# PE filler matmuls on a zero tile, a two-slot rstd_t, and a reordered last convolution with new PSUM banks

A Trainium2 kernel in raw Bass, reviewed for correctness before it was run.

## The reference

~~~python
import numpy as np
import jax
import jax.numpy as jnp
def _softmax(x, axis=-1):
    return jax.nn.softmax(x, axis=axis)
def _gelu(x):
    return jax.nn.gelu(x, approximate=True)
def _silu(x):
    return jax.nn.silu(x)
def _sigmoid(x):
    return jax.nn.sigmoid(x)
def _layernorm(x, axis=-1, eps=1e-05):
    m = jnp.mean(x, axis=axis, keepdims=True)
    v = jnp.var(x, axis=axis, keepdims=True)
    return (x - m) / jnp.sqrt(v + eps)
def _scatter_add(tgt, idx, src, axis=0):
    return tgt.at[idx].add(src)
def _segment_sum(src, seg, n):
    return jax.ops.segment_sum(src, seg, n)
kernel_name = 'mk_metaformer_d1_conv_nchw256_r4_142b62'
def setup_inputs(seed: int=0):
    np.random.seed(seed)
    _w = jnp.asarray
    def _rec_inputs():
        import jax
        import jax.numpy as jnp
        _gk = jax.random.key(seed)
        x = -0.0003929 + 0.9999 * jax.random.normal(jax.random.fold_in(_gk, 1), (16, 64, 32, 32), jnp.float32)
        return x
    x = _rec_inputs()
    def _L0_conv_setup():
        import jax, jax.numpy as jnp
        import numpy as np
        from jax import lax
        DN = ('NCHW', 'OHWI', 'NCHW')
        key = jax.random.key(seed)
        k1, k2 = jax.random.split(key)
        N, C_IN, H, W, C_OUT, K = (16, 64, 32, 32, 64, 3)
        x = jax.random.normal(k1, (N, C_IN, H, W), dtype=jnp.float32)
        stdv = 1.0 / np.sqrt(C_IN * K * K)
        weight = jax.random.uniform(k2, (C_OUT, K, K, C_IN), dtype=jnp.float32, minval=-stdv, maxval=stdv)
        return {'x': x, 'weight': weight}
    _L0_conv_all = _L0_conv_setup()
    _L0_conv_in = {k: v for k, v in _L0_conv_all.items() if k in ('weight',)}
    del _L0_conv_all
    def _L0_ffn_setup():
        import math
        import jax, jax.numpy as jnp
        import numpy as np
        CAPACITY_FACTOR = 1.25
        TOP_K = 2
        LN_EPS = 1e-05
        def _layer_norm(x, gamma, beta):
            mu = jnp.mean(x, axis=-1, keepdims=True)
            var = jnp.var(x, axis=-1, keepdims=True)
            return (x - mu) * jax.lax.rsqrt(var + LN_EPS) * gamma + beta
        key = jax.random.key(seed)
        ks = jax.random.split(key, 4)
        B, S, D, F, E = (8, 1024, 64, 128, 8)
        x = jax.random.normal(ks[0], (B, S, D), dtype=jnp.float32)
        Wr = jax.random.normal(ks[1], (D, E), dtype=jnp.float32) / np.sqrt(D)
        br = jnp.zeros((E,), jnp.float32)
        W1 = jax.random.normal(ks[2], (E, D, F), dtype=jnp.float32) / np.sqrt(D)
        b1 = jnp.zeros((E, F), jnp.float32)
        W2 = jax.random.normal(ks[3], (E, F, D), dtype=jnp.float32) / np.sqrt(F)
        b2 = jnp.zeros((E, D), jnp.float32)
        gamma = jnp.ones((D,), jnp.float32)
        beta = jnp.zeros((D,), jnp.float32)
        return {'x': x, 'Wr': Wr, 'br': br, 'W1': W1, 'b1': b1, 'W2': W2, 'b2': b2, 'gamma': gamma, 'beta': beta}
    _L0_ffn_all = _L0_ffn_setup()
    _L0_ffn_in = {k: v for k, v in _L0_ffn_all.items() if k in ('Wr', 'br', 'W1', 'b1', 'W2', 'b2', 'gamma', 'beta')}
    del _L0_ffn_all
    return {'x': x, 'L0_conv_weight': _L0_conv_in['weight'], 'L0_ffn_Wr': _L0_ffn_in['Wr'], 'L0_ffn_br': _L0_ffn_in['br'], 'L0_ffn_W1': _L0_ffn_in['W1'], 'L0_ffn_b1': _L0_ffn_in['b1'], 'L0_ffn_W2': _L0_ffn_in['W2'], 'L0_ffn_b2': _L0_ffn_in['b2'], 'L0_ffn_gamma': _L0_ffn_in['gamma'], 'L0_ffn_beta': _L0_ffn_in['beta']}
def reference(x, L0_conv_weight, L0_ffn_Wr, L0_ffn_br, L0_ffn_W1, L0_ffn_b1, L0_ffn_W2, L0_ffn_b2, L0_ffn_gamma, L0_ffn_beta):
    import jax
    import jax.numpy as jnp
    def _L0_conv_ref(x, weight):
        import jax, jax.numpy as jnp
        import numpy as np
        from jax import lax
        DN = ('NCHW', 'OHWI', 'NCHW')
        xb = jnp.sign(x)
        wb = jnp.sign(weight)
        conv_sum = lax.conv_general_dilated(xb, wb, window_strides=(1, 1), padding=[(1, 1), (1, 1)], dimension_numbers=DN)
        xpad = jnp.pad(xb, ((0, 0), (0, 0), (0, 0), (1, 1)))
        xprod = xpad[..., :-2] * xpad[..., 1:-1] * xpad[..., 2:]
        wprod = jnp.prod(wb, axis=2)[:, :, None, :]
        conv_prod = lax.conv_general_dilated(xprod, wprod, window_strides=(1, 1), padding=[(1, 1), (0, 0)], dimension_numbers=DN)
        return 0.5 * (conv_sum - conv_prod)
    def _L0_ffn_ref(x, Wr, br, W1, b1, W2, b2, gamma, beta):
        import math
        import jax, jax.numpy as jnp
        import numpy as np
        CAPACITY_FACTOR = 1.25
        TOP_K = 2
        LN_EPS = 1e-05
        def _layer_norm(x, gamma, beta):
            mu = jnp.mean(x, axis=-1, keepdims=True)
            var = jnp.var(x, axis=-1, keepdims=True)
            return (x - mu) * jax.lax.rsqrt(var + LN_EPS) * gamma + beta
        B, S, D = x.shape
        E = Wr.shape[1]
        N = B * S
        K = TOP_K
        logits = jnp.mean(x, axis=1) @ Wr + br
        routing_weights = jax.nn.softmax(logits, axis=-1)
        capacity = float(math.ceil(N * CAPACITY_FACTOR / E))
        expected_loads = routing_weights.sum(axis=0) * (N / B)
        scale = jnp.where(expected_loads > capacity, capacity / expected_loads, 1.0)
        routing_weights = jax.nn.softmax(routing_weights * scale, axis=-1)
        rw_tok = jnp.broadcast_to(routing_weights[:, None, :], (B, S, E)).reshape(N, E)
        top_w, top_i = jax.lax.top_k(rw_tok, K)
        top_w = jax.nn.softmax(top_w, axis=-1)
        xf = x.reshape(N, D)
        h = jax.nn.gelu(jnp.einsum('nd,edf->enf', xf, W1) + b1[:, None, :], approximate=False)
        y = jnp.einsum('enf,efd->end', h, W2) + b2[:, None, :]
        w_dense = jnp.zeros((N, E), x.dtype).at[jnp.arange(N)[:, None], top_i].add(top_w)
        out = jnp.einsum('ne,end->nd', w_dense, y).reshape(B, S, D)
        out = _layer_norm(out + x, gamma, beta)
        return out
    def _gn(v, G=32, eps=1e-05):
        B_, C_, H_, W_ = v.shape
        g = v.reshape(B_, G, C_ // G, H_, W_)
        m = jnp.mean(g, axis=(2, 3, 4), keepdims=True)
        s = jnp.var(g, axis=(2, 3, 4), keepdims=True)
        return ((g - m) / jnp.sqrt(s + eps)).reshape(v.shape)
    def _ln_c(v, eps=1e-06):
        m = jnp.mean(v, axis=1, keepdims=True)
        s = jnp.var(v, axis=1, keepdims=True)
        return (v - m) / jnp.sqrt(s + eps)
    def _ln_t(v, eps=1e-05):
        m = jnp.mean(v, axis=-1, keepdims=True)
        s = jnp.var(v, axis=-1, keepdims=True)
        return (v - m) / jnp.sqrt(s + eps)
    def _to_tokens(v):
        B_, C_, H_, W_ = v.shape
        return v.reshape(B_, C_, H_ * W_).transpose(0, 2, 1)
    def _from_tokens(t, like):
        B_, C_, H_, W_ = like.shape
        return t.transpose(0, 2, 1).reshape(B_, C_, H_, W_)
    x = x + _L0_conv_ref(_ln_c(x), L0_conv_weight)
    t = _to_tokens(x)
    t = t + _L0_ffn_ref(_ln_t(t), L0_ffn_Wr, L0_ffn_br, L0_ffn_W1, L0_ffn_b1, L0_ffn_W2, L0_ffn_b2, L0_ffn_gamma, L0_ffn_beta)
    x = _from_tokens(t, x)
    return x
_drawn_inputs = setup_inputs
def setup_inputs(seed=0):
    import zlib
    import numpy as np
    out = dict(_drawn_inputs(seed))
    spreads = {'L0_ffn_br': (0.0, 0.1),
     'L0_ffn_b1': (0.0, 0.8),
     'L0_ffn_b2': (0.0, 0.8),
     'L0_ffn_gamma': (1.0, 0.6),
     'L0_ffn_beta': (0.0, 0.8)}
    factors = {'L0_ffn_Wr': 8.0}
    for name, (base, spread) in spreads.items():
        noise = np.random.default_rng([zlib.crc32(name.encode()), seed]).standard_normal(out[name].shape)
        drawn = base * np.exp(spread * noise) if base else spread * noise
        out[name] = jnp.asarray(drawn.astype(out[name].dtype))
    for name, factor in factors.items():
        out[name] = (out[name] * factor).astype(out[name].dtype)
    return out
~~~

## The kernel before

This version passed the check below.

Parts that the change does not touch are left out, as marked.

~~~python
from contextlib import ExitStack
import numpy as np
import concourse.bass as bass
from concourse import mybir
N_IMG, CH, H, W = 16, 64, 32, 32
TOK = H * W
PAIRS = N_IMG // 2
EXPERTS, FFN = 8, 128
HALF = TOK // 2
ROWS_HALF = H // 2
PW = W + 2
PADDED = (H + 2) * PW
REGIONS = 2 * PADDED
QUARTER = TOK // 4
EPS_LN = 1e-5
CAPACITY = float(-(-N_IMG * TOK * 5 // (4 * EXPERTS)))
RSTD_SCALE = 128.0
W1_SCALE = 64.0
C_CENTER, C_SUM, C_IOTA8, C_PART, C_EYE, C_ONES = 0, 128, 160, 168, 169, 185
C_LOAD = C_ONES + 128
C32 = C_LOAD + 16
C_NEGMEAN, C_SPREAD, C_ID16 = 0, 128, 640
C16 = C_ID16 + 64
GROUP = [(0,), (1, 2), (3, 4), (5, 6), (7,)]
GROUPS = len(GROUP)
WIDE = 2
GROUP += [(PAIRS + p,) for p in range(PAIRS)]
GROUP_OF = {n: g for g, members in enumerate(GROUP) for n in members}
EARLY = 4
WARM_UP = 7
MAGIC = float(0x5F3759DF)
NEWTON_STEPS = 12
ZERO_OF = [0, 1, 1, 1, 2, 2, 2, 2]
def constants():
    c = np.zeros((128, C32), np.float32)
    for b in (0, 64):
        c[b:b + 64, C_CENTER + b:C_CENTER + b + 64] = np.eye(64) - 1.0 / CH
        c[b:b + 64, C_SUM + b // 64] = 1.0 / CH
    c[:, C_IOTA8:C_IOTA8 + 8] = np.arange(8) - 8
# ... lines 40 to 42 left out
    c[:, C_LOAD:C_LOAD + 16] = TOK / CAPACITY
    d = np.zeros((128, C16), np.float16)
    for b in (0, 64):
        d[b:b + 64, C_NEGMEAN + b:C_NEGMEAN + b + 64] = -1.0 / CH
    for j in range(4):
        for b in (0, 1):
            for part in (0, 2):
                d[32 * j + part + b, C_SPREAD + 128 * j + 64 * b:C_SPREAD + 128 * j + 64 * b + 64] = 1 / RSTD_SCALE
    d[0:64, C_ID16:C_ID16 + 64] = np.eye(64)
    return c, d
def metaformer(nc, x, conv_w, Wr, br, W1, b1, W2, b2, gamma, beta, const32, const16, out):
    F32, F16, I32, F8 = mybir.dt.float32, mybir.dt.float16, mybir.dt.int32, mybir.dt.float8e4
    ALU, ACT, AX = mybir.AluOpType, mybir.ActivationFunctionType, mybir.AxisListType
    LO, HI = slice(0, 64), slice(64, 128)
    IMG = (LO, HI)
    x_pairs = x.rearrange("(q b) c h w -> q (b c) (h w)", b=2)
    out_pairs = out.rearrange("(q b) c h w -> q (b c) (h w)", b=2)
    with ExitStack() as ctx:
        def sb(name, shape, dt=F32):
            return ctx.enter_context(nc.sbuf_tensor(name, shape, dt))
        def sem(name):
            return ctx.enter_context(nc.semaphore(name))
        xs = sb("xs", [128, PAIRS, TOK])
        us = sb("us", [128, PAIRS, TOK])
        conv16 = sb("conv16", [128, PAIRS, TOK], F16)
        split = sb("split", [128, PAIRS, 2, TOK], F16)
        signs = sb("signs", [128, PAIRS, REGIONS], F8)
        stack = sb("stack", [128, 3, 2, REGIONS], F8)
        edge = sb("edge", [128, PADDED], F16)
        uh = sb("uh", [128, 2, TOK], F16)
        ul = sb("ul", [128, 2, TOK], F16)
        sq = sb("sq", [128, WIDE, TOK])
        hid = signs[:].rearrange("q p n -> q (p n)").bitcast(F32)[:, 0:4 * TOK]\
            .rearrange("q (k b n) -> q k b n", k=2, b=2)
        var_t = sb("var_t", [128, HALF])
        stat = sb("stat", [128, 4, 16, 2])
        rstd_s = sb("rstd_s", [128, 16, 32], F16)
        rstd_t = sb("rstd_t", [128, HALF], F16)
        c32 = sb("c32", [128, C32])
        c16 = sb("c16", [128, C16], F16)
        cw = sb("cw", [64, 3, 3, 64])
        cws = sb("cws", [64, 3, 3, 64], F16)
        cwp = sb("cwp", [64, 3, 64], F16)
        cwo = sb("cwo", [64, 2, 3, 2, 2, 64], F16)
        cwT = sb("cwT", [128, 2, 3, 2, 64], F16)
        w1f = sb("w1f", [128, EXPERTS, FFN])
        w1s = sb("w1s", [128, EXPERTS, 2, FFN], F16)
        w2f = sb("w2f", [128, EXPERTS, CH])
        w2m = sb("w2m", [128, EXPERTS])
# ... lines 92 to 110 left out
        diag = sb("diag", [N_IMG, 2, 2, N_IMG])
        picks = sb("picks", [128, 2, 2, N_IMG])
        offs = sb("offs", [1, 2, 32], I32)
        hot = sb("hot", [EXPERTS, 32])
        wden = sb("wden", [EXPERTS, 2, N_IMG])
        b1sel = sb("b1sel", [128, 32])
        b2sel = sb("b2sel", [128, PAIRS])
        ps = ctx.enter_context(nc.psum_tensor("ps", [128, 8, 512], F32))
        cen_ps = [ps[:, b:b + 2, :] for b in (0, 5, 0, 5) + (0,) * (PAIRS - 4)]
        conv_ps = ps[:, 2:4, :]
        var_ps = ps[:, 4, :]
        spread_ps = [ps[:, b:b + 2, :] for b in (5,) * (PAIRS - 3) + (0, 5, 0)]
        misc_ps = ps[:, 7, :]
        b1_ps = ps[:, 4, 0:32]
        b2_ps = ps[:, 7, 112:112 + PAIRS]
        hid_ps = (ps[:, 0:2, :], ps[:, 2:4, :])
        y_ps = ps[:, 5:7, :]
        spread2_ps = ps[:, 7, :]
        s_x0 = [sem(f"x_half_loaded{h}") for h in range(2)]
        s_x = [sem(f"x_loaded{p}") for p in range(PAIRS)]
        s_c32 = sem("const32_loaded")
# ... lines 132 to 135 left out
        s_zero = sem("zeroed")
        s_zero_v = sem("rstd_columns_zeroed")
        s_cw_sign = sem("conv_weight_signs")
        s_cw_prep = sem("conv_weight_steps")
# ... lines 140 to 147 left out
        s_sign = sem("signs_done")
        s_keep = sem("centred_kept")
        s_edge = sem("edge_products")
        s_prod0 = sem("first_products_done")
# ... lines 152 to 192 left out
        def _(sp):
# ... lines 194 to 198 left out
            def load_weights():
                for b in range(2):
                    sp.dma_start(w1f[IMG[b], :, :], W1.rearrange("e d f -> d e f")).then_inc(s_w1, 16)
                sp.dma_start(w2f[:], W2.rearrange("e f d -> f e d")).then_inc(s_w, 16)
                sp.dma_start(b1f[:], b1).then_inc(s_w, 16)
                sp.dma_start(b2f[:], b2).then_inc(s_w, 16)
                sp.dma_start(brs[:], br.rearrange("(o e) -> o e", o=1).broadcast_to([N_IMG, EXPERTS])).then_inc(s_w, 16)
                for b in range(2):
                    sp.dma_start(wr[IMG[b], :], Wr).then_inc(s_w, 16)
                    sp.dma_start(gam[IMG[b], :], gamma.rearrange("(d o) -> d o", o=1)).then_inc(s_w, 16)
                    sp.dma_start(bet[IMG[b], :], beta.rearrange("(d o) -> d o", o=1)).then_inc(s_w, 16)
            def stack_signs(p, b):
                shifted = signs[IMG[b], p, 1:PADDED].rearrange("q (o n) -> q o n", o=1)\
# ... lines 212 to 214 left out
            def stack_own(p, b, regions):
                at = slice(PADDED * regions[0], PADDED * (regions[-1] + 1))
                sp.dma_start(stack[IMG[b], p % 3, b, at], signs[IMG[b], p, at]).then_inc(s_stack[p % 3], 16)
            def stack_pair(p):
                if p == 0:
# ... lines 220 to 233 left out
            def split_pair(p):
                sp.wait_ge(s_ul, p + 1)
                for b in range(2):
                    sp.dma_start(split[IMG[b], p, b, :], uh[IMG[b], p % 2, :]).then_inc(s_split[p], 16)
                    sp.dma_start(split[IMG[1 - b], p, b, :], ul[IMG[b], p % 2, :]).then_inc(s_split[p], 16)
            for p in range(PAIRS):
                stack_pair(p)
# ... lines 241 to 260 left out
        def _(pe):
            def centre(p, h):
                if p == 0:
                    pe.wait_ge(s_x0[h], 16)
                elif h == 0:
                    pe.wait_ge(s_x[p], 16)
                if p == 0 and h == 0:
                    pe.wait_ge(s_c32, 16)
                if p >= 2 and h == 0:
                    pe.wait_ge(s_keep, p - 1 if p < 5 else p)
                nc.tensor.matmul(cen_ps[p][:, h, :], c32[:, C_CENTER:C_CENTER + 128],
                                 xs[:, p, h * HALF:(h + 1) * HALF], start=True, stop=True).then_inc(s_cen, 1)
            def turn_conv_weights():
                pe.wait_ge(s_cw_ord, 6)
                pe.wait_ge(s_c16c, 16)
                tr = misc_ps[:, 0:384].bitcast(F16).rearrange("q (n o) -> q n o", o=64)
                n = 0
                for b in range(2):
                    for r in range(3):
                        for h in range(2):
                            mm = nc.tensor.transpose(tr[:, n, :], cwo[:, b, r, h, :, :].rearrange("o t i -> o (t i)"),
                                                     c16[0:64, C_ID16:C_ID16 + 64])
                            n += 1
                mm.then_inc(s_cw_tr, 1)
            def convolve(p, halves=(0, 1)):
                if 0 in halves:
                    pe.wait_ge(s_stack[p % 3], 64 * (p // 3 + 1) + (32 if p % 3 == 0 else 0))
                if p == 0:
                    pe.wait_ge(s_cw_done, 1)
                for h in halves:
                    if p >= 1:
                        pe.wait_ge(s_xc, 2 * (p - 1) + h + 1)
                    for r in range(3):
                        for t in range(2):
                            for b in range(2):
                                rows = padded(stack[:, p % 3, b, t * PADDED:(t + 1) * PADDED])
                                at = ROWS_HALF * h + r
                                mm = nc.tensor.matmul(conv_ps[IMG[b], h, :], cwT[:, b, r, t, :],
                                                      rows[:, at:at + ROWS_HALF, t:t + W],
                                                      start=(r == 0 and t == 0), stop=(r == 2 and t == 1),
                                                      skip_group_check=True)
                    mm.then_inc(s_conv, 1)
            def centre_conv(p):
                for h in range(2):
                    pe.wait_ge(s_c16, 2 * p + h + 1)
                    mm = nc.tensor.matmul(conv_ps[:, h, :], c16[:, C_NEGMEAN:C_NEGMEAN + 128],
                                          conv16[:, p, h * HALF:(h + 1) * HALF], start=False, stop=True,
                                          skip_group_check=True)
                    mm.then_inc(s_cc, 1)
            def variances(g):
                pairs, slot = len(GROUP[g]), GROUP[g][0] % WIDE if len(GROUP[g]) == 1 else 0
                pe.wait_ge(s_sq, GROUP[g][-1] + 1 + (g == len(GROUP) - 1))
                if g >= 1:
                    pe.wait_ge(s_vt, g)
                run = pairs * QUARTER
                for j in range(4):
                    if pairs == 1:
                        runs = sq[:, slot, j * run:(j + 1) * run]
                    else:
                        runs = sq[:, 1 - j // 2, (j % 2) * run:(j % 2 + 1) * run]
                    mm = nc.tensor.matmul(var_ps[32 * j:32 * j + 32, 0:run], c32[:, C_SUM:C_SUM + 32],
                                          runs, start=True, stop=True)
                mm.then_inc(s_var, 1)
            def spread(p):
                g = GROUP_OF[p]
                if p == GROUP[g][0]:
                    pe.wait_ge(s_rt, g + 1)
                if p == 0:
                    pe.wait_ge(s_keep, 4)
                elif p < PAIRS - 3:
                    pe.wait_ge(s_u, p)
                elif p == PAIRS - 3:
                    pe.wait_ge(s_keep, PAIRS)
                else:
                    pe.wait_ge(s_u, p - 1)
                for h in range(2):
                    if len(GROUP[g]) == 1:
                        for j in range(2):
                            q = 2 * h + j
                            mm = nc.tensor.matmul(spread_ps[p][:, h, j * QUARTER:(j + 1) * QUARTER],
                                                  c16[:, C_SPREAD + 128 * q:C_SPREAD + 128 * (q + 1)],
                                                  rstd_t[:, 0:QUARTER], start=True, stop=True)
                    else:
                        q = 2 * (p - GROUP[g][0]) + h
                        mm = nc.tensor.matmul(spread_ps[p][:, h, :],
                                              c16[:, C_SPREAD + 128 * q:C_SPREAD + 128 * (q + 1)],
                                              rstd_t[:], start=True, stop=True)
                mm.then_inc(s_sp, 1)
            pe.wait_ge(s_zero_v, 1)
            blank = rstd_s[:].rearrange("q a c -> q (a c)")
            for i in range(WARM_UP):
                nc.tensor.matmul(var_ps, blank[:, 0:128], blank, start=True, stop=True)
            for p in range(2):
                centre(p, 0)
                centre(p, 1)
                if p == 0:
                    turn_conv_weights()
            centre(2, 0)
            centre(2, 1)
            for p in range(PAIRS - 1):
                convolve(p)
                if p + 3 < PAIRS:
                    centre(p + 3, 0)
                centre_conv(p)
                if p + 3 < PAIRS:
                    centre(p + 3, 1)
                if p >= 3:
                    spread(p - 3)
                if p >= 1 and p == GROUP[GROUP_OF[p - 1]][-1] + 1:
                    variances(GROUP_OF[p - 1])
            spread(PAIRS - 4)
            convolve(PAIRS - 1, (0,))
            variances(GROUPS - 2)
            convolve(PAIRS - 1, (1,))
            centre_conv(PAIRS - 1)
            spread(PAIRS - 3)
            spread(PAIRS - 2)
            variances(GROUPS - 1)
            spread(PAIRS - 1)
            pe.wait_ge(s_ublk, 3)
            nc.tensor.matmul(misc_ps[0:N_IMG, 0:8], ublk[:].rearrange("q b n -> q (b n)"), wr[:],
                             start=True, stop=True).then_inc(s_route_pe, 1)
            pe.wait_ge(s_route["weights1"], 1)
            nc.tensor.matmul(misc_ps[0:N_IMG, 8:16], c32[0:N_IMG, C_LOAD:C_LOAD + N_IMG], weight[:, 0, :],
                             start=True, stop=True).then_inc(s_route_pe, 1)
            pe.wait_ge(s_route["diagonals"], 2)
            nc.tensor.matmul(misc_ps[:, 16:80], c32[0:N_IMG, C_ONES:C_ONES + 128],
                             diag[:].rearrange("q a k n -> q (a k n)"), start=True, stop=True).then_inc(s_route_pe, 1)
            def chosen_b1():
                pe.wait_ge(s_route["hot"], 1)
                nc.tensor.matmul(b1_ps, b1f[:], hot[:], start=True, stop=True).then_inc(s_route_pe, 1)
            def chosen_b2():
                pe.wait_ge(s_route["dense"], 2)
                for b in range(2):
                    mm = nc.tensor.matmul(b2_ps[IMG[b], :], b2f[:], wden[:, 0, b * PAIRS:(b + 1) * PAIRS],
                                          start=True, stop=True)
                mm.then_inc(s_route_pe, 1)
            def up(p, k, b):
                u = 2 * (2 * p + k) + b
# ... lines 400 to 406 left out
                for h in range(2):
                    for part in range(2):
                        mm = nc.tensor.matmul(hid_ps[b][:, h, :], table[:, bass.ds(e + part * FFN, FFN)],
                                              split[:, p, b, h * HALF:(h + 1) * HALF],
                                              start=(part == 0), stop=(part == 1))
                mm.then_inc(s_up, 1)
            def down(p, k, halves=(0, 1)):
                if 0 in halves:
                    pe.wait_ge(s_gelu, 2 * (2 * p + k) + 2)
                    pe.wait_ge(s_w2s, 4 * p + 2 * k + 2)
                    if k == 0 and p >= 1:
                        pe.wait_ge(s_z, p)
                for h in halves:
                    for b in range(2):
                        mm = nc.tensor.matmul(y_ps[IMG[b], h, :], w2sel[:, k, b, p, :],
                                              hid[:, k, b, h * HALF:(h + 1) * HALF],
                                              start=(k == 0), stop=(k == 1), skip_group_check=True)
                    mm.then_inc(s_down, 1)
            def spread_out(p, h):
                if h == 0:
                    pe.wait_ge(s_rt, GROUPS + p + 1)
                if p == 0 and h == 0:
                    pe.wait_ge(s_route["biases"], 2)
                if 1 <= p + h and p < PAIRS - 1:
                    pe.wait_ge(s_zr, 2 * p + h)
                to = spread2_ps if p < PAIRS - 1 else ps[:, h, :]
                for j in range(2):
                    q = 2 * h + j
                    mm = nc.tensor.matmul(to[:, j * QUARTER:(j + 1) * QUARTER],
                                          c16[:, C_SPREAD + 128 * q:C_SPREAD + 128 * (q + 1)], rstd_t[:, 0:QUARTER],
                                          start=True, stop=True)
                mm.then_inc(s_sp2, 1)
            pe.wait_ge(s_w1l, 1)
            pe.wait_ge(s_route["offsets"], 1)
            chosen_b1()
            last = PAIRS - 1
            for p in range(PAIRS):
                up(p, 0, 0)
                up(p, 0, 1)
# ... lines 446 to 457 left out
                if 1 <= p < last:
                    variances(GROUPS + p - 1)
            down(last, 0, (0,))
            variances(GROUPS + last - 1)
            down(last, 0, (1,))
            down(last, 1)
            for p in range(last - 1, last + 1):
                if p == last:
                    variances(GROUPS + p)
                for h in range(2):
                    spread_out(p, h)
        @block.scalar
        def _(act):
            act.dma_start(c32[:], const32).then_inc(s_c32, 16)
            act.dma_start(cw[:], conv_w).then_inc(s_cw, 16)
            act.dma_start(c16[:], const16).then_inc(s_c16c, 16)
            act.wait_ge(s_cw, 16)
            nc.scalar.activation(cws[:], cw[:], ACT.Sign).then_inc(s_cw_sign, 1)
            def signs_of(p):
# ... lines 477 to 480 left out
                        act.wait_ge(s_cen, h + 1)
                        nc.scalar.activation(grid[:, h * ROWS_HALF:(h + 1) * ROWS_HALF, :],
                                             cen_ps[p][:, h, :].rearrange("q (r c) -> q r c", c=W), ACT.Sign,
                                             saturate=False).then_inc(s_sign0, 1)
                else:
                    act.wait_ge(s_cen, 2 * p + 2)
                    nc.scalar.activation(grid, cen_ps[p].rearrange("q h (r c) -> q (h r) c", c=W), ACT.Sign,
                                         saturate=False).then_inc(s_sign, 1)
                nc.scalar.activation(us[:, p, :], cen_ps[p].rearrange("q h n -> q (h n)"), ACT.Copy).then_inc(s_keep, 1)
            def keep_conv(p):
                for h in range(2):
                    act.wait_ge(s_conv, 2 * p + h + 1)
                    nc.scalar.activation(conv16[:, p, h * HALF:(h + 1) * HALF], conv_ps[:, h, :],
                                         ACT.Copy).then_inc(s_c16, 1)
            def square(n, h=None):
                if n < PAIRS:
                    act.wait_ge(s_xc, 2 * n + 2)
                else:
                    act.wait_ge(s_z, n - PAIRS + (h or 0) + 1)
                if n >= WIDE and not h:
                    act.wait_ge(s_var, GROUP_OF[n - WIDE] + 1)
                at = slice(0, TOK) if h is None else slice(h * HALF, (h + 1) * HALF)
                nc.scalar.activation(sq[:, n % WIDE, at], us[:, n % PAIRS, at], ACT.Square).then_inc(s_sq, 1)
            def token_high(p):
                act.wait_ge(s_u, p + 1)
                if p >= 2:
                    act.wait_ge(s_split[p - 2], 64)
                nc.scalar.activation(uh[:, p % 2, :], us[:, p, :], ACT.Copy).then_inc(s_uh, 1)
            for p in range(3):
                signs_of(p)
            for p in range(PAIRS):
                if p >= 1:
                    square(p - 1)
                keep_conv(p)
                if p + 3 < PAIRS:
                    signs_of(p + 3)
                if p == 3:
                    act.wait_ge(s_w1, 32)
                    nc.scalar.activation(w1s[:, :, 0, :], w1f[:], ACT.Copy, scale=W1_SCALE).then_inc(s_w1h, 1)
                if p >= PAIRS - 2:
                    token_high(p - (PAIRS - 2))
            square(PAIRS - 1)
            for p in range(2, EARLY):
                token_high(p)
            for n, (source, result) in enumerate(((logit[:, 0, :], expo[:, 0, :]), (logit[:, 1, :], expo[:, 1, :]),
                                                  (top8[:, 0:2], top_exp[:]))):
                if n < 2:
                    act.wait_ge(s_route[f"shift{n + 1}"], 1)
                else:
                    act.wait_ge(s_route["negated"], 1)
# ... lines 531 to 560 left out
        def _(pool):
# ... lines 562 to 599 left out
            for p in range(PAIRS):
                if p + 1 < PAIRS:
                    select_w2(p + 1)
                nc.gpsimd.tensor_tensor(out=xs[:, p, :], in0=xs[:, p, :], in1=conv16[:, p, :],
                                        op=ALU.add).then_inc(s_res, 1)
                if 1 <= p <= PAIRS - EARLY:
                    token_low(p + EARLY - 1)
            for n, p in enumerate((PAIRS - 3, PAIRS - 2)):
                pool.wait_ge(s_beta, n + 1)
                pool.wait_ge(s_res, p + 1)
                nc.gpsimd.tensor_tensor(out=xs[:, p, :], in0=us[:, p, :], in1=xs[:, p, :],
                                        op=ALU.add).then_inc(s_o_pool, 1)
        @block.vector
        def _(dve):
            nc.vector.memset(rstd_s[:], 0.0).then_inc(s_zero_v, 1)
            nc.vector.memset(ublk[:], 0.0).then_inc(s_ublk, 1)
            def edges(p):
                if p == 0:
                    dve.wait_ge(s_sign0, 2)
                else:
                    dve.wait_ge(s_sign, p)
                if p == 1:
                    dve.wait_ge(s_prod0, 1)
                elif p >= 2:
                    dve.wait_ge(s_prod, p - 1)
                nc.vector.tensor_tensor(out=edge[:, 1:PADDED - 1], in0=signs[:, p, 0:PADDED - 2],
                                        in1=signs[:, p, 2:PADDED], op=ALU.mult).then_inc(s_edge, 1)
            def order_conv_weights():
                dve.wait_ge(s_cw_sign, 1)
                nc.vector.tensor_tensor(out=cwp[:], in0=cws[:, :, 0, :], in1=cws[:, :, 1, :], op=ALU.mult).then_inc(s_cw_prep, 1)
                dve.wait_ge(s_cw_prep, 1)
                nc.vector.scalar_tensor_tensor(out=cwo[:, 0, :, 1, 0, :], in0=cwp[:], scalar=-0.5, in1=cws[:, :, 2, :],
                                               op0=ALU.mult, op1=ALU.mult).then_inc(s_cw_ord, 1)
                nc.vector.scalar_tensor_tensor(out=cwo[:, 1, :, 1, 1, :], in0=cwp[:], scalar=-0.5, in1=cws[:, :, 2, :],
                                               op0=ALU.mult, op1=ALU.mult).then_inc(s_cw_ord, 1)
                nc.vector.tensor_scalar(cwo[:, 0, :, 0, :, :], cws[:, :, 0:2, :], 0.5, None, ALU.mult).then_inc(s_cw_ord, 1)
                for t in range(2):
                    i = nc.vector.tensor_scalar(cwo[:, 1, :, 0, t, :], cws[:, :, 1 - t, :], 0.5, None, ALU.mult)
                    if t == 1:
                        i.then_inc(s_cw_ord, 1)
                nc.vector.tensor_scalar(cwo[:, 0, :, 1, 1, :], cws[:, :, 2, :], 0.5, None, ALU.mult).then_inc(s_cw_ord, 1)
                nc.vector.tensor_scalar(cwo[:, 1, :, 1, 0, :], cws[:, :, 2, :], 0.5, None, ALU.mult).then_inc(s_cw_ord, 1)
            def expert_weights():
                dve.wait_ge(s_w1h, 1)
                nc.vector.scalar_tensor_tensor(out=w1s[:, :, 1, :], in0=w1f[:], scalar=W1_SCALE, in1=w1s[:, :, 0, :],
                                               op0=ALU.mult, op1=ALU.subtract).then_inc(s_w1l, 1)
                dve.wait_ge(s_w, 16 * 10)
                nc.vector.tensor_reduce(w2m[:], w2f[:], AX.X, ALU.add).then_inc(s_w2c, 1)
                nc.vector.tensor_reduce(b2m[:], b2f[:], AX.X, ALU.add).then_inc(s_w2c, 1)
                dve.wait_ge(s_w2c, 2)
                mean = w2m[:].rearrange("q (e o) -> q e o", o=1).broadcast_to([128, EXPERTS, CH])
                nc.vector.scalar_tensor_tensor(out=w2f[:], in0=mean, scalar=-1.0 / CH, in1=w2f[:],
                                               op0=ALU.mult, op1=ALU.add).then_inc(s_w2c, 1)
                nc.vector.scalar_tensor_tensor(out=b2f[:], in0=b2m[:].broadcast_to([EXPERTS, CH]), scalar=-1.0 / CH,
                                               in1=b2f[:], op0=ALU.mult, op1=ALU.add).then_inc(s_w2c, 1)
            def inverse_deviations(g):
                pairs = len(GROUP[g])
                run, blocks = pairs * QUARTER, pairs * 8
                v, y, a, b = (stat[:, i, 0:blocks, :] for i in range(4))
                dve.wait_ge(s_var, g + 1)
                nc.vector.transpose(var_t[:, 0:run], var_ps[:, 0:run]).then_inc(s_vt, 1)
                dve.wait_ge(s_vt, g + 1)
                last = [NEWTON_STEPS * g]
# ... lines 663 to 666 left out
                V = nc.vector
                step(V.tensor_scalar(v, var_t[:, 0:run].rearrange("q (a c) -> q a c", c=32)[:, :, 0:2],
                                     RSTD_SCALE ** -2, EPS_LN * RSTD_SCALE ** -2, ALU.mult, ALU.add))
                step(V.tensor_scalar(y.bitcast(I32), v.bitcast(I32), -0.5, MAGIC, ALU.mult, ALU.add))
                step(V.tensor_tensor(out=a, in0=y, in1=y, op=ALU.mult))
                step(V.tensor_tensor(out=a, in0=a, in1=v, op=ALU.mult))
                step(V.tensor_scalar(b, a, 0.375, -1.25, ALU.mult, ALU.add))
                step(V.tensor_tensor(out=b, in0=b, in1=a, op=ALU.mult))
                step(V.scalar_tensor_tensor(out=y, in0=b, scalar=1.875, in1=y, op0=ALU.add, op1=ALU.mult))
                step(V.tensor_tensor(out=a, in0=y, in1=y, op=ALU.mult))
                step(V.scalar_tensor_tensor(out=a, in0=a, scalar=-0.5, in1=v, op0=ALU.mult, op1=ALU.mult))
                step(V.scalar_tensor_tensor(out=y, in0=a, scalar=1.5, in1=y, op0=ALU.add, op1=ALU.mult))
                if g == 0:
                    dve.wait_ge(s_zero_v, 1)
                step(V.tensor_copy(rstd_s[:, 0:blocks, 0:2], y))
                step(V.tensor_tensor(out=rstd_s[:, 0:blocks, 2:4], in0=y, in1=rstd_s[:, 0:blocks, 0:2],
                                     op=ALU.subtract))
                assert last[0] == NEWTON_STEPS * (g + 1)
                if 1 <= g <= GROUPS:
                    dve.wait_ge(s_sp, GROUP[g - 1][-1] + 1)
                elif g > GROUPS:
                    dve.wait_ge(s_sp2, 2 * (g - GROUPS))
                nc.vector.transpose(rstd_t[:, 0:run], rstd_s[:, 0:blocks, :].rearrange("q a c -> q (a c)")).then_inc(s_rt, 1)
            def residual(p):
                for h in range(2):
                    half = us[:, p, h * HALF:(h + 1) * HALF]
                    dve.wait_ge(s_cc, 2 * p + h + 1)
                    nc.vector.tensor_tensor(out=half, in0=half, in1=conv_ps[:, h, :], op=ALU.add).then_inc(s_xc, 1)
            def tokens(p):
                dve.wait_ge(s_sp, p + 1)
                nc.vector.scalar_tensor_tensor(out=us[:, p, :], in0=us[:, p, :], scalar=1.0,
                                               in1=spread_ps[p].rearrange("q h n -> q (h n)"), op0=ALU.mult, op1=ALU.mult,
                                               accum_out=usum[:, p:p + 1]).then_inc(s_u, 1)
            order_conv_weights()
            edges(0)
            dve.wait_ge(s_edge, 1)
            nc.vector.tensor_tensor(out=signs[:, 0, PADDED + 1:2 * PADDED - 1], in0=edge[:, 1:PADDED - 1],
                                    in1=signs[:, 0, 1:PADDED - 1], op=ALU.mult, saturate=False).then_inc(s_prod0, 1)
            dve.wait_ge(s_cw_tr, 1)
            nc.vector.tensor_copy(cwT[:].rearrange("q b r t o -> q (b r t o)"),
                                  misc_ps[:, 0:384].bitcast(F16)).then_inc(s_cw_done, 1)
            for p in range(1, 3):
                edges(p)
            for p in range(PAIRS - 1):
                residual(p)
                if p >= 3:
                    tokens(p - 3)
                if p >= 1 and p == GROUP[GROUP_OF[p - 1]][-1] + 1:
                    inverse_deviations(GROUP_OF[p - 1])
                if p == 4:
                    expert_weights()
            tokens(PAIRS - 4)
            inverse_deviations(GROUPS - 2)
            residual(PAIRS - 1)
            tokens(PAIRS - 3)
            tokens(PAIRS - 2)
            inverse_deviations(GROUPS - 1)
            tokens(PAIRS - 1)
            dve.wait_ge(s_u, PAIRS)
            dve.wait_ge(s_ublk, 1)
            nc.vector.tensor_copy(ublk[LO, 0, :], usum[LO, :]).then_inc(s_ublk, 1)
            nc.vector.tensor_copy(ublk[HI, 1, :], usum[HI, :]).then_inc(s_ublk, 1)
            V = nc.vector
            def then(name, i, value=1):
                i.then_inc(s_route[name], 1)
                dve.wait_ge(s_route[name], value)
            dve.wait_ge(s_route_pe, 1)
            then("logits", V.scalar_tensor_tensor(out=logit[:, 0, :], in0=misc_ps[0:16, 0:8], scalar=1.0 / TOK,
                                                  in1=brs[:], op0=ALU.mult, op1=ALU.add))
            V.tensor_reduce(neg_top[:, 0:1], logit[:, 0, :], AX.X, ALU.max, negate=True).then_inc(s_route["shift1"], 1)
            dve.wait_ge(s_route_act, 1)
            then("inverse", V.reciprocal(inverse[:, 0:1], total[:, 0:1]), 1)
            V.tensor_scalar(weight[:, 0, :], expo[:, 0, :], inverse[:, 0:1], None,
                            ALU.mult).then_inc(s_route["weights1"], 1)
            dve.wait_ge(s_route_pe, 2)
            then("relief", V.reciprocal(relief[:], misc_ps[0:16, 8:16]))
            then("scaled", V.scalar_tensor_tensor(out=logit[:, 1, :], in0=relief[:], scalar=1.0, in1=weight[:, 0, :],
                                                  op0=ALU.min, op1=ALU.mult))
            V.tensor_reduce(neg_top[:, 1:2], logit[:, 1, :], AX.X, ALU.max, negate=True).then_inc(s_route["shift2"], 1)
            dve.wait_ge(s_route_act, 2)
            then("inverse", V.reciprocal(inverse[:, 1:2], total[:, 1:2]), 2)
            then("weights2", V.tensor_scalar(weight[:, 1, :], expo[:, 1, :], inverse[:, 1:2], None, ALU.mult))
            V.tensor_reduce(neg_top[:, 2:3], weight[:, 1, :], AX.X, ALU.max, negate=True).then_inc(s_route["negated"], 1)
            then("top", V.max(top8[:], weight[:, 1, :]))
            then("top", V.max_index(top8_at[:], top8[:], weight[:, 1, :]), 2)
# ... lines 752 to 775 left out
            def mixture(p, h=None):
                at = slice(0, TOK) if h is None else slice(h * HALF, (h + 1) * HALF)
                dve.wait_ge(s_down, 4 * p + 4 - (h == 0))
                nc.vector.scalar_tensor_tensor(out=us[:, p, at], in0=y_ps.rearrange("q h n -> q (h n)")[:, at],
                                               scalar=b2sel[:, p:p + 1], in1=us[:, p, at],
                                               op0=ALU.add, op1=ALU.add).then_inc(s_z, 1)
            def normalise(p, h):
                dve.wait_ge(s_sp2, 2 * p + h + 1)
                half = us[:, p, h * HALF:(h + 1) * HALF]
                spread = spread2_ps if p < PAIRS - 1 else ps[:, h, :]
                nc.vector.scalar_tensor_tensor(out=half, in0=half, scalar=gam[:], in1=spread,
                                               op0=ALU.mult, op1=ALU.mult).then_inc(s_zr, 1)
            def output(p, h=None):
# ... lines 789 to 791 left out
                nc.vector.scalar_tensor_tensor(out=xs[:, p, at], in0=us[:, p, at], scalar=bet[:], in1=xs[:, p, at],
                                               op0=ALU.add, op1=ALU.add).then_inc(s_o, 1)
            last = PAIRS - 1
            for p in range(PAIRS):
# ... lines 796 to 812 left out
_INS = ["x", "L0_conv_weight", "L0_ffn_Wr", "L0_ffn_br", "L0_ffn_W1", "L0_ffn_b1", "L0_ffn_W2", "L0_ffn_b2",
        "L0_ffn_gamma", "L0_ffn_beta"]
def kernel(**inputs):
# ... lines 816 to 821 left out
    for name, a in [(n, np.ascontiguousarray(inputs[n])) for n in _INS] + [("const32", c32), ("const16", c16)]:
        arrays[f"in_{name}"] = a
        args.append(nc.dram_tensor(f"in_{name}", a.shape, _mybir.dt.from_np(a.dtype), kind="ExternalInput").ap())
    args.append(nc.dram_tensor("out_0", (N_IMG, CH, H, W), _mybir.dt.float32, kind="ExternalOutput").ap())
# ... lines 826 to 828 left out
~~~

## The change

The change keeps the tensor engine busy at the start and again before the first convolution, with matmuls on a dedicated zero tile, so that its clock stays up. It double-buffers `rstd_t` so that a new group's inverse deviations need not wait for the previous group's spreads. The last pair's convolution moves to banks 0 and 1 and is issued earlier, with the late spreads moved to banks 2-3 and 5-6. ScalarE, VectorE and the expert-weight preparation are reordered to match.

~~~diff
--- before.py
+++ after.py
@@ -26,9 +26,9 @@
 WIDE = 2
 GROUP += [(PAIRS + p,) for p in range(PAIRS)]
 GROUP_OF = {n: g for g, members in enumerate(GROUP) for n in members}
 EARLY = 4
-WARM_UP = 7
+FILL_START, FILL_CONV = 7, 11
 MAGIC = float(0x5F3759DF)
 NEWTON_STEPS = 12
 ZERO_OF = [0, 1, 1, 1, 2, 2, 2, 2]
 def constants():
@@ -67,8 +67,9 @@
         conv16 = sb("conv16", [128, PAIRS, TOK], F16)
         split = sb("split", [128, PAIRS, 2, TOK], F16)
         signs = sb("signs", [128, PAIRS, REGIONS], F8)
         stack = sb("stack", [128, 3, 2, REGIONS], F8)
+        zeros = sb("zeros", [128, HALF], F16)
         edge = sb("edge", [128, PADDED], F16)
         uh = sb("uh", [128, 2, TOK], F16)
         ul = sb("ul", [128, 2, TOK], F16)
         sq = sb("sq", [128, WIDE, TOK])
@@ -76,9 +77,9 @@
             .rearrange("q (k b n) -> q k b n", k=2, b=2)
         var_t = sb("var_t", [128, HALF])
         stat = sb("stat", [128, 4, 16, 2])
         rstd_s = sb("rstd_s", [128, 16, 32], F16)
-        rstd_t = sb("rstd_t", [128, HALF], F16)
+        rstd_t = sb("rstd_t", [128, 2, HALF], F16)
         c32 = sb("c32", [128, C32])
         c16 = sb("c16", [128, C16], F16)
         cw = sb("cw", [64, 3, 3, 64])
         cws = sb("cws", [64, 3, 3, 64], F16)
@@ -116,11 +117,11 @@
         b1sel = sb("b1sel", [128, 32])
         b2sel = sb("b2sel", [128, PAIRS])
         ps = ctx.enter_context(nc.psum_tensor("ps", [128, 8, 512], F32))
         cen_ps = [ps[:, b:b + 2, :] for b in (0, 5, 0, 5) + (0,) * (PAIRS - 4)]
-        conv_ps = ps[:, 2:4, :]
+        conv_ps = [ps[:, b:b + 2, :] for b in (2,) * (PAIRS - 1) + (0,)]
         var_ps = ps[:, 4, :]
-        spread_ps = [ps[:, b:b + 2, :] for b in (5,) * (PAIRS - 3) + (0, 5, 0)]
+        spread_ps = [ps[:, b:b + 2, :] for b in (5,) * (PAIRS - 4) + (2, 5, 2, 5)]
         misc_ps = ps[:, 7, :]
         b1_ps = ps[:, 4, 0:32]
         b2_ps = ps[:, 7, 112:112 + PAIRS]
         hid_ps = (ps[:, 0:2, :], ps[:, 2:4, :])
@@ -287,24 +288,26 @@
                     pe.wait_ge(s_stack[p % 3], 64 * (p // 3 + 1) + (32 if p % 3 == 0 else 0))
                 if p == 0:
                     pe.wait_ge(s_cw_done, 1)
                 for h in halves:
-                    if p >= 1:
+                    if 1 <= p < PAIRS - 1:
                         pe.wait_ge(s_xc, 2 * (p - 1) + h + 1)
+                    elif p == PAIRS - 1:
+                        pe.wait_ge(s_keep, PAIRS)
                     for r in range(3):
                         for t in range(2):
                             for b in range(2):
                                 rows = padded(stack[:, p % 3, b, t * PADDED:(t + 1) * PADDED])
                                 at = ROWS_HALF * h + r
-                                mm = nc.tensor.matmul(conv_ps[IMG[b], h, :], cwT[:, b, r, t, :],
+                                mm = nc.tensor.matmul(conv_ps[p][IMG[b], h, :], cwT[:, b, r, t, :],
                                                       rows[:, at:at + ROWS_HALF, t:t + W],
                                                       start=(r == 0 and t == 0), stop=(r == 2 and t == 1),
                                                       skip_group_check=True)
                     mm.then_inc(s_conv, 1)
             def centre_conv(p):
                 for h in range(2):
                     pe.wait_ge(s_c16, 2 * p + h + 1)
-                    mm = nc.tensor.matmul(conv_ps[:, h, :], c16[:, C_NEGMEAN:C_NEGMEAN + 128],
+                    mm = nc.tensor.matmul(conv_ps[p][:, h, :], c16[:, C_NEGMEAN:C_NEGMEAN + 128],
                                           conv16[:, p, h * HALF:(h + 1) * HALF], start=False, stop=True,
                                           skip_group_check=True)
                     mm.then_inc(s_cc, 1)
             def variances(g):
@@ -326,53 +329,58 @@
                 if p == GROUP[g][0]:
                     pe.wait_ge(s_rt, g + 1)
                 if p == 0:
                     pe.wait_ge(s_keep, 4)
-                elif p < PAIRS - 3:
+                elif p < PAIRS - 4:
                     pe.wait_ge(s_u, p)
-                elif p == PAIRS - 3:
-                    pe.wait_ge(s_keep, PAIRS)
+                elif p == PAIRS - 4:
+                    pe.wait_ge(s_xc, 2 * (PAIRS - 1))
                 else:
                     pe.wait_ge(s_u, p - 1)
                 for h in range(2):
                     if len(GROUP[g]) == 1:
                         for j in range(2):
                             q = 2 * h + j
                             mm = nc.tensor.matmul(spread_ps[p][:, h, j * QUARTER:(j + 1) * QUARTER],
                                                   c16[:, C_SPREAD + 128 * q:C_SPREAD + 128 * (q + 1)],
-                                                  rstd_t[:, 0:QUARTER], start=True, stop=True)
+                                                  rstd_t[:, g % 2, 0:QUARTER], start=True, stop=True)
                     else:
                         q = 2 * (p - GROUP[g][0]) + h
                         mm = nc.tensor.matmul(spread_ps[p][:, h, :],
                                               c16[:, C_SPREAD + 128 * q:C_SPREAD + 128 * (q + 1)],
-                                              rstd_t[:], start=True, stop=True)
+                                              rstd_t[:, g % 2, :], start=True, stop=True)
                 mm.then_inc(s_sp, 1)
+            def fill(n):
+                for i in range(n):
+                    nc.tensor.matmul(misc_ps, zeros[:, 0:128], zeros[:], start=True, stop=True)
             pe.wait_ge(s_zero_v, 1)
-            blank = rstd_s[:].rearrange("q a c -> q (a c)")
-            for i in range(WARM_UP):
-                nc.tensor.matmul(var_ps, blank[:, 0:128], blank, start=True, stop=True)
+            fill(FILL_START)
             for p in range(2):
                 centre(p, 0)
                 centre(p, 1)
                 if p == 0:
                     turn_conv_weights()
             centre(2, 0)
             centre(2, 1)
+            fill(FILL_CONV)
             for p in range(PAIRS - 1):
                 convolve(p)
+                if p == PAIRS - 2:
+                    centre_conv(p)
+                    convolve(p + 1)
+                    spread(p - 3)
+                    continue
                 if p + 3 < PAIRS:
                     centre(p + 3, 0)
                 centre_conv(p)
                 if p + 3 < PAIRS:
                     centre(p + 3, 1)
-                if p >= 3:
+                if 3 <= p < PAIRS - 1:
                     spread(p - 3)
-                if p >= 1 and p == GROUP[GROUP_OF[p - 1]][-1] + 1:
+                if 1 <= p < PAIRS - 1 and p == GROUP[GROUP_OF[p - 1]][-1] + 1:
                     variances(GROUP_OF[p - 1])
             spread(PAIRS - 4)
-            convolve(PAIRS - 1, (0,))
             variances(GROUPS - 2)
-            convolve(PAIRS - 1, (1,))
             centre_conv(PAIRS - 1)
             spread(PAIRS - 3)
             spread(PAIRS - 2)
             variances(GROUPS - 1)
@@ -432,9 +440,10 @@
                 to = spread2_ps if p < PAIRS - 1 else ps[:, h, :]
                 for j in range(2):
                     q = 2 * h + j
                     mm = nc.tensor.matmul(to[:, j * QUARTER:(j + 1) * QUARTER],
-                                          c16[:, C_SPREAD + 128 * q:C_SPREAD + 128 * (q + 1)], rstd_t[:, 0:QUARTER],
+                                          c16[:, C_SPREAD + 128 * q:C_SPREAD + 128 * (q + 1)],
+                                          rstd_t[:, (GROUPS + p) % 2, 0:QUARTER],
                                           start=True, stop=True)
                 mm.then_inc(s_sp2, 1)
             pe.wait_ge(s_w1l, 1)
             pe.wait_ge(s_route["offsets"], 1)
@@ -486,12 +495,12 @@
                     act.wait_ge(s_cen, 2 * p + 2)
                     nc.scalar.activation(grid, cen_ps[p].rearrange("q h (r c) -> q (h r) c", c=W), ACT.Sign,
                                          saturate=False).then_inc(s_sign, 1)
                 nc.scalar.activation(us[:, p, :], cen_ps[p].rearrange("q h n -> q (h n)"), ACT.Copy).then_inc(s_keep, 1)
-            def keep_conv(p):
-                for h in range(2):
+            def keep_conv(p, halves=(0, 1)):
+                for h in halves:
                     act.wait_ge(s_conv, 2 * p + h + 1)
-                    nc.scalar.activation(conv16[:, p, h * HALF:(h + 1) * HALF], conv_ps[:, h, :],
+                    nc.scalar.activation(conv16[:, p, h * HALF:(h + 1) * HALF], conv_ps[p][:, h, :],
                                          ACT.Copy).then_inc(s_c16, 1)
             def square(n, h=None):
                 if n < PAIRS:
                     act.wait_ge(s_xc, 2 * n + 2)
@@ -507,19 +516,22 @@
                     act.wait_ge(s_split[p - 2], 64)
                 nc.scalar.activation(uh[:, p % 2, :], us[:, p, :], ACT.Copy).then_inc(s_uh, 1)
             for p in range(3):
                 signs_of(p)
-            for p in range(PAIRS):
+            for p in range(PAIRS - 1):
                 if p >= 1:
                     square(p - 1)
                 keep_conv(p)
                 if p + 3 < PAIRS:
                     signs_of(p + 3)
                 if p == 3:
                     act.wait_ge(s_w1, 32)
                     nc.scalar.activation(w1s[:, :, 0, :], w1f[:], ACT.Copy, scale=W1_SCALE).then_inc(s_w1h, 1)
-                if p >= PAIRS - 2:
-                    token_high(p - (PAIRS - 2))
+            token_high(0)
+            keep_conv(PAIRS - 1, (0,))
+            square(PAIRS - 2)
+            keep_conv(PAIRS - 1, (1,))
+            token_high(1)
             square(PAIRS - 1)
             for p in range(2, EARLY):
                 token_high(p)
             for n, (source, result) in enumerate(((logit[:, 0, :], expo[:, 0, :]), (logit[:, 1, :], expo[:, 1, :]),
@@ -610,8 +622,9 @@
                 nc.gpsimd.tensor_tensor(out=xs[:, p, :], in0=us[:, p, :], in1=xs[:, p, :],
                                         op=ALU.add).then_inc(s_o_pool, 1)
         @block.vector
         def _(dve):
+            nc.vector.memset(zeros[:], 0.0).then_inc(s_zero_v, 1)
             nc.vector.memset(rstd_s[:], 0.0).then_inc(s_zero_v, 1)
             nc.vector.memset(ublk[:], 0.0).then_inc(s_ublk, 1)
             def edges(p):
                 if p == 0:
@@ -676,23 +689,23 @@
                 step(V.tensor_tensor(out=a, in0=y, in1=y, op=ALU.mult))
                 step(V.scalar_tensor_tensor(out=a, in0=a, scalar=-0.5, in1=v, op0=ALU.mult, op1=ALU.mult))
                 step(V.scalar_tensor_tensor(out=y, in0=a, scalar=1.5, in1=y, op0=ALU.add, op1=ALU.mult))
                 if g == 0:
-                    dve.wait_ge(s_zero_v, 1)
+                    dve.wait_ge(s_zero_v, 2)
                 step(V.tensor_copy(rstd_s[:, 0:blocks, 0:2], y))
                 step(V.tensor_tensor(out=rstd_s[:, 0:blocks, 2:4], in0=y, in1=rstd_s[:, 0:blocks, 0:2],
                                      op=ALU.subtract))
                 assert last[0] == NEWTON_STEPS * (g + 1)
-                if 1 <= g <= GROUPS:
-                    dve.wait_ge(s_sp, GROUP[g - 1][-1] + 1)
-                elif g > GROUPS:
-                    dve.wait_ge(s_sp2, 2 * (g - GROUPS))
-                nc.vector.transpose(rstd_t[:, 0:run], rstd_s[:, 0:blocks, :].rearrange("q a c -> q (a c)")).then_inc(s_rt, 1)
+                if 2 <= g <= GROUPS + 1:
+                    dve.wait_ge(s_sp, GROUP[g - 2][-1] + 1)
+                elif g > GROUPS + 1:
+                    dve.wait_ge(s_sp2, 2 * (g - 1 - GROUPS))
+                nc.vector.transpose(rstd_t[:, g % 2, 0:run], rstd_s[:, 0:blocks, :].rearrange("q a c -> q (a c)")).then_inc(s_rt, 1)
             def residual(p):
                 for h in range(2):
                     half = us[:, p, h * HALF:(h + 1) * HALF]
                     dve.wait_ge(s_cc, 2 * p + h + 1)
-                    nc.vector.tensor_tensor(out=half, in0=half, in1=conv_ps[:, h, :], op=ALU.add).then_inc(s_xc, 1)
+                    nc.vector.tensor_tensor(out=half, in0=half, in1=conv_ps[p][:, h, :], op=ALU.add).then_inc(s_xc, 1)
             def tokens(p):
                 dve.wait_ge(s_sp, p + 1)
                 nc.vector.scalar_tensor_tensor(out=us[:, p, :], in0=us[:, p, :], scalar=1.0,
                                                in1=spread_ps[p].rearrange("q h n -> q (h n)"), op0=ALU.mult, op1=ALU.mult,
@@ -712,13 +725,13 @@
                 if p >= 3:
                     tokens(p - 3)
                 if p >= 1 and p == GROUP[GROUP_OF[p - 1]][-1] + 1:
                     inverse_deviations(GROUP_OF[p - 1])
-                if p == 4:
+                if p == 3:
                     expert_weights()
+            residual(PAIRS - 1)
             tokens(PAIRS - 4)
             inverse_deviations(GROUPS - 2)
-            residual(PAIRS - 1)
             tokens(PAIRS - 3)
             tokens(PAIRS - 2)
             inverse_deviations(GROUPS - 1)
             tokens(PAIRS - 1)
~~~

## The check

The check is the build for the chip, then a run in the instruction-level simulator with its race detector on. The run must end, and the outputs must be finite and agree with the reference within bounds. The ways it can end:

A. it passes
B. a data race: two accesses to the same memory (SBUF, PSUM or DRAM) that nothing orders, a PSUM bank conflict among them
C. a semaphore race: a wait that different increments can meet, or an increment or clear that is not ordered with a wait and can change what the wait sees
D. deadlock or hang: instructions wait on each other for ever, whether the build finds the cycle, the simulator stops, or the run times out
E. NaN or inf turns up in an output or on the way
F. wrong values: finite, but they differ from the reference by more than the check allows
G. a read of memory that was never written or still holds another tile's data, or an access out of bounds
H. the build refuses the kernel: no space, an operand or instruction that the hardware rules do not allow, or a check of the builder such as low-precision accumulation
I. the chip stops the program with an error

## The review, before the run

**Bank 7, the place that deserves the least trust.** `fill(n)` writes all 512 columns of `misc_ps` and contains no wait. It is called twice.

- `fill(FILL_START)` comes before `turn_conv_weights()` in PE order. Nothing else has used bank 7 by then, so it is safe.
- `fill(FILL_CONV)` comes after `centre(2, 1)` and before `convolve(0)`. By then `turn_conv_weights` has put the twelve transposes into `misc_ps[:, 0:384]`. VectorE must copy them out with `nc.vector.tensor_copy(cwT..., misc_ps[:, 0:384].bitcast(F16)).then_inc(s_cw_done, 1)`.

The only shown PE wait on `s_cw_done` is inside `convolve(0)`, which is after the fill. The waits between the transposes and the fill are `s_x[1]`, `s_x[2]` and, in `centre(2, 0)`, `s_keep >= 1`.

- `s_x` is a load.
- `s_keep` 1 is ScalarE's copy of pair 0 from `cen_ps[0]`. That follows ScalarE's two Sign halves and says nothing about VectorE.

On VectorE the copy stands behind `edges(0)`, which itself waits for `s_sign0` 2, then behind the `s_edge` wait and the first product. Both paths start from the same Sign results, and neither waits for the other. The eleven zero matmuls and the copy therefore touch the same bank and partitions unordered.

If the fill wins, `cwT` is zero for the whole kernel. If they overlap, it is the cross-engine collision described on the Trainium skill's page "PSUM — Partial Sum Buffer". The old warm-up ran only once, before the transposes, and wrote `var_ps`, so it had no such hazard.

**Start-up semaphore.** The `zeros` memset is the first `s_zero_v` increment and the `rstd_s` memset the second, both from VectorE in order. PE waits for 1 and `inverse_deviations(0)` for 2. Safe.

**`rstd_t` slots.** Group g writes slot `g % 2`, so it must wait for the readers of g-2.
- g=2, 3, 4, 5, 6 wait for `s_sp` 1, 3, 5, 7, 8, the last spread of groups 0 to 4.
- g=7 waits for `s_sp2` 2, which is both halves of `spread_out(0)`; g=8 waits for 4.
- The readers use `g % 2` and `(GROUPS + p) % 2`. Safe.

**Banks 0-1.** `convolve(7)` waits for `s_keep` 8, so `cen_ps[7]` has been read. The later `hid_ps[0]` use is behind the routing chain, which follows `residual(7)` on VectorE. Safe.

**Banks 2-3.** `spread(4)` waits for `s_xc` 14, so `residual(6)` has finished. ScalarE's read of `conv_ps[6]` precedes that through `s_c16`. `spread(6)` waits for `s_u` 5, which is `tokens(4)`. Safe.

**Banks 5-6.** `spread(3)`, `spread(5)` and `spread(7)` wait for `s_u` 3, 4 and 6, the previous reader each time. Safe.

**Accumulation.** Between `convolve(7)` and `centre_conv(7)` PE writes only banks 5-6, 2-3 and 4. The open sums in banks 0-1 keep their bits.

**Deadlock at the tail.**
- PE runs `convolve(7)`, `spread(3)`, `spread(4)`, `variances(3)`, `centre_conv(7)`.
- `variances(3)` needs `s_sq` 7. ScalarE reaches `square(6)` after `token_high(0)` (`s_u` 1) and half 0 of `keep_conv(7)`.
- `centre_conv(7)` needs `s_c16` 15 and 16.
- VectorE waits in `residual(7)` for `s_cc` 15 and 16. PE needs nothing from VectorE after `tokens(3)` to get there. No cycle.

**Earlier `expert_weights`.** It needs `s_w1h` from ScalarE's step 3 and `s_w` 160. `load_weights` issues those loads right behind the W1 loads that ScalarE already waits for at that step. No cycle.

**Space and types.** The change adds 2 KiB per partition. The shown tensors, plus an estimate for the omitted ones, come to about 205,000 bytes against about 212,800 usable. The fill operands are fp16 `[128,128]` and `[128,512]` into one fp32 bank. Legal and initialised.

Chances: A 4%, B 87%, C 1%, D 2%, E 1%, F 4%, G 0.5%, H 0.5%, I 0%.

Forecast: B.

## The result

The version failed with a data race.

~~~text
PsumBankConflict: PSUM bank conflict (core 0): DVE READ(ps) and the earlier PE WRITE(ps) both use PSUM bank 7, partitions 0-31, and nothing orders them: the earlier instruction is PE instruction #36 and engine DVE is only synchronized with PE instructions through #21. Two engines may not access one 2048-byte PSUM bank within the same 32-partition quadrant at the same time, reads included and whether or not their bytes overlap (here partitions 0-127 on PE and 0-127 on DVE): the bank is one single-ported RAM per partition and the hardware does not arbitrate. On trn2 the NEFF runs to completion and NRT reports TRAINIUM_NC_ERROR_TYPE_PSUM_COLLISION (NRT_EXEC_COMPLETED_WITH_ERR, code 1004), a colliding read can return corrupted data and a colliding Activation or DVE write is mostly dropped; measured for every pairing of a PE write, an Activation read or write and a DVE read or write in one block, clean across quadrants and across banks. Order the two with a semaphore wait, or put them on different banks. (neuron-cc's scheduler fences such pairs, in a pass concourse does not run; Tile serializes the accesses to each PSUM bank.)
Prior Instruction I-226 :  PE Matmult out=[dt.float32@ps_set+3584:[[4096, 128], [1, 512]]] in=[dt.float16@zeros_set:[[512, 128], [1, 512]], dt.float16@zeros_set:[[512, 128], [1, 128]]] start_tensor_calc=True stop_tensor_calc=True tile_size=(128, 128) tile_position=(0, 0) 
Current Instruction I-2342 : DVE TensorCopy wait:S[conv_weights_turned]>=1 out=[dt.float16@cwT_set:[[768, 128], [1, 768]]] in=[dt.float16@ps_set+7168:[[8192, 128], [1, 768]]]  update:S[conv_weights_ready]++1
~~~

## The repair

A later version passed the same check. Against the failing version:

~~~diff
--- before.py
+++ after.py
@@ -343,21 +343,21 @@
                             mm = nc.tensor.matmul(spread_ps[p][:, h, j * QUARTER:(j + 1) * QUARTER],
                                                   c16[:, C_SPREAD + 128 * q:C_SPREAD + 128 * (q + 1)],
                                                   rstd_t[:, g % 2, 0:QUARTER], start=True, stop=True)
                     else:
                         q = 2 * (p - GROUP[g][0]) + h
                         mm = nc.tensor.matmul(spread_ps[p][:, h, :],
                                               c16[:, C_SPREAD + 128 * q:C_SPREAD + 128 * (q + 1)],
                                               rstd_t[:, g % 2, :], start=True, stop=True)
                 mm.then_inc(s_sp, 1)
-            def fill(n):
+            def fill(n, bank=4):
                 for i in range(n):
-                    nc.tensor.matmul(misc_ps, zeros[:, 0:128], zeros[:], start=True, stop=True)
+                    nc.tensor.matmul(ps[:, bank, :], zeros[:, 0:128], zeros[:], start=True, stop=True)
             pe.wait_ge(s_zero_v, 1)
             fill(FILL_START)
             for p in range(2):
                 centre(p, 0)
                 centre(p, 1)
                 if p == 0:
                     turn_conv_weights()
             centre(2, 0)
             centre(2, 1)
~~~

## Why

The fault is the second call of `fill`. The change defines it as `nc.tensor.matmul(misc_ps, zeros[:, 0:128], zeros[:], start=True, stop=True)`, and `misc_ps` is `ps[:, 7, :]`. The call `fill(FILL_CONV)` stands after `centre(2, 1)` and before `convolve(0)`.

At that point bank 7 still holds live data. `turn_conv_weights()` has put twelve transposes into `misc_ps[:, 0:384]`, and its last one does `mm.then_inc(s_cw_tr, 1)`. VectorE waits on that with `dve.wait_ge(s_cw_tr, 1)` and copies the columns to `cwT`, raising `s_cw_done`.

That wait orders the copy after the transposes only. For the fill to be safe in bank 7 at that point, PE would have to wait for the copy before filling. Its only shown wait on `s_cw_done` is in `convolve(0)`, after the fill. Between the transposes and the fill PE waits for `s_x[1]`, `s_x[2]` and `s_keep` 1, and none of these follows the copy.

Counting only the matmuls and transposes that PE issues, from 1, reproduces the tool's numbers:

- `fill(FILL_START)` is 1 to 7.
- `centre(0, 0)` and `centre(0, 1)` are 8 and 9.
- The twelve transposes are 10 to 21.
- The four matmuls of `centre` for pairs 1 and 2 are 22 to 25.
- `fill(FILL_CONV)` is 26 to 36.

So "only synchronized with PE instructions through #21" is the last transpose, known through `s_cw_tr`. "PE instruction #36" is the last filler. Its output at `ps_set+3584` is 7 × 512, column 0 of bank 7. The copy reads 768 fp16 elements from `ps_set+7168`, which are fp32 columns 0 to 383 of the same bank, so the bytes overlap as well.

The repair changes only the target: `def fill(n, bank=4):` and `nc.tensor.matmul(ps[:, bank, :], ...)`. Bank 4 is `var_ps`. Its first shown use after the fills is `variances(0)`, later in PE order and with `start=True`. VectorE's shown read of it comes after `dve.wait_ge(s_var, g + 1)`. Both fills are therefore ordered before every shown reader of the bank by PE order and that semaphore. This cures the race; it does not merely quiet the checker.

The same line also moves `fill(FILL_START)`, which was not at fault. The `bank` parameter has no effect of its own, since neither shown call passes it. The other parts of the change (two slots of `rstd_t`, the new convolution and spread banks, the reordering on ScalarE and VectorE) are untouched by the repair, and the repaired version passes.

Another cure would be `pe.wait_ge(s_cw_done, 1)` before `fill(FILL_CONV)`. It would hold the filler back until the copy is done, and was not run.

The evidence does not settle what values `cwT` would have held, since the run stopped at the conflict.

## On a chip

The fault can show there, depending on timing. The Trainium skill's page on PSUM says that two engines on one bank and quadrant at once raise an error without arbitration and that colliding reads mostly return wrong data. Even without an overlap in time, a filler that runs before the copy leaves zeros in the columns that become `cwT`, which follows from the code; which order a chip would take is not shown.

## The review in hindsight

The forecast was right, and so was the cause. The deciding step was to list every PE wait between the transposes and the fill (`s_x[1]`, `s_x[2]` and `s_keep >= 1`) and to note that the only shown PE wait on `s_cw_done` is "inside `convolve(0)`, which is after the fill". It then traced `s_keep` 1 back to ScalarE and the copy back to `edges(0)`, and found that neither path waits for the other.

The comparison with the old warm-up, which ran once before the transposes and wrote `var_ps`, pointed at what had become new, and the repair goes back to that bank. No real flaw appears in this argument. The closures for `rstd_t`, the other banks and the tail agree with the repaired version's pass.

## What to carry to other kernels

A matmul whose result nobody wants still writes a PSUM bank, so give it the same check as any other write: who last put data there, who has yet to read it, and which wait puts that read before the filler. When such filler is moved or called a second time, repeat the check at each call site, because a bank that was idle at the first call may hold live data at the second. A semaphore that orders the reader after the producer does not order the next writer after the reader.
